# A change to a kernel

A Trainium2 kernel in raw Bass. Each change is traced through the code before it is run; then its result is given, and at the end why.

## The inputs

From the reference program:

~~~python
kernel_name = 'mk_seq_preln_d1_jaxref_r8_5503c7'
~~~

The reference program's inputs, by name, type and shape:

~~~text
L0_attn_x: float32 [8, 512, 256]
L0_attn_Wq: float32 [256, 256]
L0_attn_Wk: float32 [256, 256]
L0_attn_Wv: float32 [256, 256]
L0_attn_Wo: float32 [256, 256]
L0_attn_lambda_q1: float32 [8]
L0_attn_lambda_k1: float32 [8]
L0_attn_lambda_q2: float32 [8]
L0_attn_lambda_k2: float32 [8]
L0_attn_gamma: float32 [16]
L0_ffn_w1: float32 [682, 256]
L0_ffn_w3: float32 [682, 256]
L0_ffn_w2: float32 [256, 682]
~~~

## The kernel

This version passes the check below. Parts that the changes do not touch are left out, as marked.

~~~python
from contextlib import ExitStack
import numpy as np
import concourse.bass as bass
from concourse import mybir
F32, BF16, F16 = mybir.dt.float32, mybir.dt.bfloat16, mybir.dt.float16
ALU = mybir.AluOpType
ACT = mybir.ActivationFunctionType
AX = mybir.AxisListType
B, T, E = 8, 512, 256
H, HD = 16, 8
VD = 2 * HD
P = 128
NT = T // P
EC = E // P
HIDDEN = int(2 * E * 4 / 3)
HB = 114
NB = -(-HIDDEN // HB)
HPAD = HB * NB
QUADS = 2 * H // 4
SLOTS = 8
ROWS = 32
BLOCK = ROWS // (HD // 2)
SHIFT_ROW = 6
MAX_ROWS = 32
LAMBDA_INIT = 0.8 - 0.6 * float(np.exp(-0.3 * 12))
EPS = 1e-5
ROOT_VD = float(VD) ** 0.5
SQUARE_MAX = 2.0 ** 62 * (1 - 2.0 ** -20)
MEAN_MAX = 2.0 ** 124 * (1 - 2.0 ** -18)
SCALE = HD ** -0.5
HALF_SUM = 2.0 ** 15
ROW_SUM = 2.0 ** 9
SHIFT_UNIT = 2.0 ** 14
SECOND_SCALE = 2.0 ** -12
FLOOR = 1e-30
PASSES = ((0, 0), (0, 1), (1, 0))
Q_BLOCKS = ((0, 1, 2), (2, 1, 1))
K_BLOCKS = ((0, 2, 2), (1, 1, 1))
PV_SLOTS = (0, 2, 4, 6)
TILES = 16 * QUADS
AHEAD = 18
JOBS = {}
def _place(t, *job):
    JOBS.setdefault(t, []).append(job)
X1T_LAG = 2
AT_LAG = 2
X1T_AT = (6, 8)
QK_AT = (11, 13, 15, 19)
AT_AT = (17, 18)
OP_AT = (21, 23)
X2T_AT = (30, 32)
A_AT = (35, 39, 45, 49, 53, 59)
B_AT = (37, 43, 47, 51, 55, 61)
DN_AT = (3, 5, 7, 27)
V_AT = (29, 31)
LN1_AT = (0, 2, 3)
LN2_AT = (24, 27, 27)
ROPE_AT = {14: (0, 6), 22: (6, 10), 31: (10, 14), 37: (14, 16)}
OUT_AT = {3: 0, 11: 1, 19: 2, 32: 3, 38: 4, 43: 5, 51: 6, 59: 7}
CAST_AT = {21: (0, 1), 35: (2, 3)}
# ... lines 61 to 78 left out
LAST_JOBS = {}
# ... lines 80 to 83 left out
def jobs_at(t, i):
    return (LAST_JOBS if i == B else JOBS).get(t, ())
ORDER = [job for t in sorted(JOBS) for job in JOBS[t]]
HELD = {"S": 1.0, "ST": 0.9, "OT": 1.5, "MT": 1.4, "X1T": 2.5, "QK": 1.4, "V": 1.4, "AT": 2.5, "OP": 2.5, "X2T": 2.5, "A": 2.5,
# ... lines 88 to 102 left out
BANK = _banks()
PRE_USED = {("X1T", c): c for c in range(EC)} | {("QK", j): 2 + j for j in range(4)} | {("V", h): 6 + h for h in range(2)}
POST_USED = ({("AT", n): n for n in range(2)} | {("OP", n): 2 + n for n in range(2)} | {("X2T", n): 4 + n for n in range(2)}
             | {("A", m): 6 + 2 * m for m in range(NB)} | {("B", m): 7 + 2 * m for m in range(NB)})
NPRE, NPOST = len(PRE_USED), len(POST_USED)
def job_batch(cat, name, k, i):
    if cat == "pre":
        return i + 1, k
    if cat == "post":
        return i - 1, k
    if cat == "down":
        return i - 2, k
    if name == "OT":
        return (i, k - 2) if k >= 2 else (i - 1, k + 6)
    return (i, k + 1) if k < 7 else (i + 1, 0)
def wait(eng, sem, value):
    if value > 0:
        eng.wait_ge(sem, value)
def build(nc, x, wqk, wv, wo, w1, w3, w2, rope, ident_in, pads, lam_in, gamma_in, out):
    with ExitStack() as ctx:
        def sb(name, shape, dt):
            return ctx.enter_context(nc.sbuf_tensor(name, shape, dt))
        def pb(name, shape, dt):
            return ctx.enter_context(nc.psum_tensor(name, shape, dt))
        def sem(name):
            return ctx.enter_context(nc.semaphore(name))
        scratch = [nc.dram_tensor(f"stack_{s}", [2 * H, ROWS, T], F16).ap() for s in "qk"]
        ident = sb("ident", [P, P], F32)
        identh = sb("identh", [P, P], F16)
        ones = sb("ones", [P, P], F32)
        minus_half = sb("minus_half", [P, 8], F32)
        eps = sb("eps", [P, 8], F32)
        wqk_parts = sb("wqk_parts", [P, 2, EC, 4, P], F16)
        wv_parts = sb("wv_parts", [P, 2, EC, E], F16)
        wo_parts = sb("wo_parts", [P, 2, EC, E], F16)
        unscale = sb("unscale", [P, 4], F32)
        upscale = sb("upscale", [P, 4], F32)
        qk_l1 = sb("qk_l1", [P, 2], F32)
        exp_scale = sb("exp_scale", [P, 1], F32)
        t13 = sb("t13", [P, 2, EC, HPAD], F16)
        t2 = sb("t2", [HB, NB, E], F16)
        cos_sin = sb("cos_sin", [P, 2, T], F32)
        gcol = sb("gcol", [P, 3], F32)
        o_scale = sb("o_scale", [P, 1], F32)
        lam_v = sb("lam_v", [P, 4, HD], F32)
        lam_p = sb("lam_p", [P, 2, HD], F32)
        lam_s = sb("lam_s", [P, 2], F32)
        lam_e = sb("lam_e", [P, 2], F32)
        neg_lam = sb("neg_lam", [P, 1], F32)
        abs_sums = sb("abs_sums", [P, 5], F32)
        scales = sb("scales", [P, 3], F32)
        half = sb("half", [P, 3], F32)
        neg_half = sb("neg_half", [P, 3], F32)
        s13 = sb("s13", [P, 1], F32)
        out_scale = sb("out_scale", [P, 1], F32)
        q_stack = sb("q_stack", [P, QUADS, T], F16)
        k_stack = sb("k_stack", [P, QUADS, T], F16)
        probs = sb("probs", [P, 2, NT, 4, T], F32)
        v_sb = sb("v_sb", [P, 2, NT, H, VD + 1], F32)
        x_pre = sb("x_pre", [P, NT, E], F32)
        x_res = sb("x_res", [P, NT, E], F32)
        x1n = sb("x1n", [P, NT, E], F32)
        g = x1n[0:HB].rearrange("p (a n) e -> p a (n e)", a=2)
        xhT = sb("xhT", [P, 2, EC, T], F16)
        raw = sb("raw", [P, 4, T], F32)
        roped_even = sb("roped_even", [P, 2, T], F32)
        rope_tmp = sb("rope_tmp", [P, T], F32)
        parts = sb("parts", [P, 2, 2, 2, T], F16)
        row_max = sb("row_max", [P, 2, NT, 4], F32)
        max_scaled = sb("max_scaled", [P, NT, 4], F32)
        max_parts = sb("max_parts", [P, 4, 2, NT], F16)
        max_rows = sb("max_rows", [MAX_ROWS, 2, P], F16)
        o_sb = sb("o_sb", [P, T], F32)
        o_recip = sb("o_recip", [P, NT, 4], F32)
        o_scaled = sb("o_scaled", [P, 2, NT, 4, VD], F32)
        o_diff = sb("o_diff", [P, NT, 2, VD], F32)
        o_sq = sb("o_sq", [P, NT, 2, VD], F32)
        o_sum = sb("o_sum", [P, 8, VD // 2], F32)
        o_ms = sb("o_ms", [P, 8], F32)
        o_in = sb("o_in", [P, 8], F32)
        o_rms = sb("o_rms", [P, 8], F32)
        o_rms_in = sb("o_rms_in", [P, 8], F32)
        attn = sb("attn", [P, NT, E], F32)
        attnT = sb("attnT", [P, EC, T], F32)
        attn_parts = attnT[:, :, :].rearrange("p c t -> p (c t)").bitcast(F16).rearrange("p (a c t) -> p a c t", a=2, c=EC)
        x2 = sb("x2", [P, 2, NT, E], F32)
        x2n = attnT[:, :, :].rearrange("p c (n e) -> p (c n) e", e=E)
        stats = [sb(f"stats{n}", [P, NT, 6], F32) for n in (1, 2)]
        mean_var = [sb(f"mean_var{n}", [P, NT, 2], F32) for n in (1, 2)]
        var_eps = [sb(f"var_eps{n}", [P, NT], F32) for n in (1, 2)]
        neg_mean = [sb(f"neg_mean{n}", [P, NT], F32) for n in (1, 2)]
        rstd = [sb(f"rstd{n}", [P, NT], F32) for n in (1, 2)]
        x2T = sb("x2T", [P, 2, EC, T], F16)
        th = x_res[0:HB].rearrange("p (a n) e -> p a (n e)", a=2)
        gate = sb("gate", [HB, T], F32)
        gT = sb("gT", [HB, 2, NB, T], F16)
        late = probs[:, 1].rearrange("p c s t -> p (c s t)")
        w13_raw = late[:, 0:2 * EC * HPAD].rearrange("p (w c h) -> p w c h", w=2, c=EC)
        w2_raw = late[0:HB, 2 * EC * HPAD:2 * EC * HPAD + NB * E].rearrange("p (m e) -> p m e", m=NB)
        below = late[:, 2 * EC * HPAD + NB * E:2 * EC * HPAD + NB * E + NB * E]
        raw_at = 2 * EC * HPAD + 2 * NB * E
        wqk_raw = late[:, raw_at:raw_at + EC * 4 * P].rearrange("p (c j m) -> p c j m", c=EC, j=4)
        wv_raw = late[:, raw_at + EC * 4 * P:raw_at + EC * 4 * P + EC * E].rearrange("p (c e) -> p c e", c=EC)
        wo_raw = late[:, raw_at + EC * 4 * P + EC * E:raw_at + EC * 4 * P + 2 * EC * E].rearrange("p (c e) -> p c e", c=EC)
        banks = [pb(f"bank{n}", [P, T], F32) for n in range(7)]
        o_bank = pb("o_bank", [P, T], F32)
        ld_x = sem("ld_x")
        ld_xres = sem("ld_xres")
        ld_w = {n: sem(f"ld_{n}") for n in ("ident", "qk", "rope", "vo", "tern", "small", "pads")}
        scr_written = sem("scr_written")
        stack_loaded = [sem(f"stack_loaded{q}") for q in range(QUADS)]
        shift_loaded = [sem(f"shift_loaded{n}") for n in range(2)]
        out_stored = [sem(f"out_stored{n}") for n in range(2)]
        consts = sem("consts")
        abs_done = sem("abs_done")
# ... lines 218 to 261 left out
        QK_READY = 2
        OUT_STEPS = 9
        CASTS, ROPE = 4, 16
        def rope_count(b, n):
            return ROPE * (b - 1) + 2 + n
# ... lines 267 to 280 left out
        def max_slot(m, j):
            return 2 * (1 - m % 2) + j
        def runs(cat, name, k, att, pre, post, down):
            if cat == "pre":
                return pre
            if cat == "post":
                return post
            if cat == "down":
                return down
            if name == "OT":
                return att if k >= 2 else post
            return att if k < 7 else pre
        def bank_number(name, n, b):
            if b == B - 1 and name == "X2T":
                return n
            if b == B - 1 and name in ("A", "B"):
                return 2 + (2 * n + "AB".index(name)) % 5
            return BANK[name, n]
        def job_bank(name, n, b):
            return banks[bank_number(name, n, b)]
        x_v = x.rearrange("b (n p) e -> b p n e", p=P)
        out_v = out.rearrange("b (n p) e -> b p n e", p=P)
        block = ctx.enter_context(nc.Block())
        @block.sync
        def _(sp):
            def load_x(b, dst, done):
                sp.dma_start(dst[:, :, :], x_v[b]).then_inc(done, 16)
            def write_part(side, part):
                rows = scratch[side].rearrange("h (f c a) t -> (h f) c (a t)", c=BLOCK // 2, a=2)
                first, step, count = (Q_BLOCKS, K_BLOCKS)[side][part]
                src = parts[:, side, part].rearrange("p a t -> p (a t)")
                sp.dma_start(rows[:, first:first + step * (count - 1) + 1:step],
                             src.unsqueeze(1).to_broadcast([P, count, 2 * T])).then_inc(scr_written, 16)
            def write_parts(side, b):
                if side == 0:
                    for q in range(QUADS):
                        wait(sp, stack_loaded[q], 32 * b)
                sp.wait_ge(rope_step, rope_count(b, 8 if side == 0 else 16))
                for part in range(2):
                    write_part(side, part)
            def load_stack(b, q):
                if q == 0:
                    sp.wait_ge(scr_written, 64 * b + 64)
                if q == QUADS - 1:
                    wait(sp, st_ready, 128 * b)
                for side, dst in enumerate((q_stack, k_stack)):
                    src = scratch[side].rearrange("(g s) r t -> g (s r) t", s=4)
                    sp.dma_start(dst[:, q, :], src[q]).then_inc(stack_loaded[q], 16)
            def load_shift(b, q):
                sp.wait_ge(mt_used, 8 * b + q + 1)
                for slot in range(4):
                    row = ROWS * slot + SHIFT_ROW
                    sp.dma_start(q_stack[row:row + 2, q, :],
                                 max_rows[8 * slot:8 * slot + 8, q % 2, :]).then_inc(shift_loaded[q % 2], 16)
            def iteration(i, att, pre, post, down):
                if pre and not post:
                    sp.wait_ge(ln_out[0], 4)
                if pre:
                    load_x(i + 1, x_pre, ld_x)
                if att and post:
                    load_stack(i, 7)
                if post:
                    wait(sp, post_used, NPOST * (i - 1))
                    load_x(i - 1, x_res, ld_xres)
                for k in range(QUADS):
                    if down and k == 4:
                        sp.wait_ge(down_used, NT * (i - 1))
                        sp.dma_start(out_v[i - 2], x2[:, i % 2, :, :]).then_inc(out_stored[i % 2], 16)
                    if att and k < 7:
                        load_shift(i, k + 1)
                    if pre:
                        if k == 3:
                            write_parts(0, i + 1)
                        if k == 4:
                            write_parts(1, i + 1)
                            for q in range(4):
                                load_stack(i + 1, q)
                        if k == 5:
                            load_stack(i + 1, 4)
                        if k == 6:
                            load_stack(i + 1, 5)
                        if k == 7:
                            load_shift(i + 1, 0)
                if pre:
                    load_stack(i + 1, 6)
            load_x(0, x_pre, ld_x)
            sp.dma_start(ident[:, :], ident_in).then_inc(ld_w["ident"], 16)
            sp.dma_start(wqk_raw, wqk.rearrange("(c p) j m -> p c j m", p=P)).then_inc(ld_w["qk"], 16)
            sp.dma_start(cos_sin[:, :, :], rope.rearrange("a p t -> p a t")).then_inc(ld_w["rope"], 16)
            sp.dma_start(lam_v[:, :, :], lam_in.partition_broadcast(P)).then_inc(ld_w["small"], 16)
            sp.dma_start(gcol[:, :], gamma_in).then_inc(ld_w["small"], 16)
            for w, src in enumerate((w1, w3)):
                sp.dma_start(w13_raw[:, w], src.rearrange("(c p) h -> p c h", p=P)).then_inc(ld_w["tern"], 16)
            sp.dma_start(w2_raw, w2.rearrange("(m p) e -> p m e", p=HB)).then_inc(ld_w["tern"], 16)
            sp.dma_start(wv_raw, wv.rearrange("(c p) e -> p c e", p=P)).then_inc(ld_w["vo"], 16)
            sp.dma_start(wo_raw, wo.rearrange("(c p) e -> p c e", p=P)).then_inc(ld_w["vo"], 16)
            for side in range(2):
                spare = scratch[side].rearrange("h (f r) t -> h f (r t)", r=BLOCK)[:, :, SHIFT_ROW * T:]
                sp.dma_start(spare, pads[side:side + 1].to_broadcast([2 * H, HD // 2, (BLOCK - SHIFT_ROW) * T])
                             ).then_inc(ld_w["pads"], 16)
            for done, value, side, part in ((cast_done, 2, 0, 0), (cast_done, 4, 1, 0), (rope_step, 2, 0, 1),
                                            (first_rope, 14, 1, 1)):
                sp.wait_ge(done, value)
                write_part(side, part)
            sp.wait_ge(ld_w["pads"], 32)
            for q in range(QUADS):
                load_stack(0, q)
            load_shift(0, 0)
            iteration(0, True, True, False, False)
            iteration(1, True, True, True, False)
            for i in range(2, B - 1):
                iteration(i, True, True, True, True)
            iteration(B - 1, True, False, True, True)
            iteration(B, False, False, True, True)
            iteration(B + 1, False, False, False, True)
            for n in range(2):
                sp.wait_ge(out_stored[n], 16 * (B // 2))
        @block.tensor
        def _(pe):
            last_on_bank = {}
            def take_bank(name, n, b):
                x = bank_number(name, job_slot.get((name, n), n), b)
                if x in last_on_bank:
                    used, value = released(*last_on_bank[x])
                    wait(pe, used, value)
                last_on_bank[x] = (name, n, b)
                return banks[x]
            job_slot = {("OT", q): (q + 2) % 8 for q in range(8)} | {("MT", q): (q - 1) % 8 for q in range(8)}
            def transposed_scores(b, q, m):
                if m == 0:
                    sem_q = shift_loaded[q % 2]
                    pe.wait_ge(sem_q, 256 * b + 64 * (q // 2) + 64)
                chunk, pair = m // 2, m % 2
                for j in range(2):
                    bank = take_bank("ST", 16 * q + 2 * m + j, b)
                    rows = slice(ROWS * (2 * pair + j), ROWS * (2 * pair + j) + ROWS)
                    pe.matmul(bank[:, :], k_stack[rows, q, chunk * P:chunk * P + P],
                              q_stack[rows, q, :], start=True, stop=True).then_inc(st_ready, 1)
            def scores(b, q, m):
                if m == 0:
                    pe.wait_ge(stack_loaded[q], 32 * b + 32)
                tile = m // 2
                for j in range(2):
                    bank = take_bank("S", 16 * q + 2 * m + j, b)
                    rows = slice(ROWS * max_slot(m, j), ROWS * max_slot(m, j) + ROWS)
                    pe.matmul(bank[:, :], q_stack[rows, q, tile * P:tile * P + P],
                              k_stack[rows, q, :], start=True, stop=True).then_inc(s_ready, 1)
            def values(b, q, c):
                pe.wait_ge(exp_done, 128 * b + 16 * q + 4 * c + 4)
                if q == 0 and c == 0:
                    pe.wait_ge(pre_used, NPRE * b + NPRE)
                if c == 0:
                    wait(pe, o_copied, 8 * b + q)
                for slot in range(4):
                    head = 2 * q + slot // 2
                    mm = pe.matmul(o_bank[32 * slot:32 * slot + VD + 1, :], v_sb[:, b % 2, c, head, :],
                                   probs[:, q % 2, c, slot, :], start=(c == 0), stop=(c == NT - 1))
                mm.then_inc(pv_done, 1)
            def transpose_tiles(d, src, idn):
                for n in range(NT):
                    t = pe.transpose(d[:, n * P:n * P + P], src(n), idn)
                return t
            def dense(name, n, b):
                d = take_bank(name, n, b)
                if name == "X1T":
                    pe.wait_ge(ln_out[0], 4 * b + 4)
                    transpose_tiles(d, lambda t: x1n[:, t, n * P:n * P + P], ident[:, :]).then_inc(pre_ready, 1)
                elif name == "QK":
                    pe.wait_ge(pre_used, NPRE * b + QK_READY)
                    for c in range(EC):
                        for w, a in PASSES:
                            mm = pe.matmul(d[:, :], wqk_parts[:, w, c, n, :], xhT[:, a, c, :],
                                           start=(c == 0 and (w, a) == PASSES[0]), stop=(c == EC - 1 and (w, a) == PASSES[-1]))
                    mm.then_inc(pre_ready, 1)
                elif name == "V":
                    for t in range(2 * n, 2 * n + 2):
                        for c in range(EC):
                            for w, a in PASSES:
                                mm = pe.matmul(d[:, (t % 2) * E:(t % 2) * E + E], xhT[:, a, c, t * P:t * P + P],
                                               wv_parts[:, w, c, :], start=(c == 0 and (w, a) == PASSES[0]),
                                               stop=(c == EC - 1 and (w, a) == PASSES[-1]))
                    mm.then_inc(pre_ready, 1)
                elif name == "MT":
                    pe.wait_ge(max_split, 8 * b + n + 1)
                    d16 = d[:, :].bitcast(F16)
                    pe.transpose(d16[0:MAX_ROWS, 0:P], max_parts[:, :, :, :].rearrange("p s x n -> p (s x n)"),
                                 identh[:, :]).then_inc(mt_ready, 1)
                elif name == "OT":
                    pe.wait_ge(o_copied, 8 * b + n + 1)
                    transpose_tiles(d, lambda t: o_sb[:, t * P:t * P + P], ident[:, :]).then_inc(ot_ready, 1)
                elif name == "AT":
                    pe.wait_ge(o_norm, 8 * b + 8)
                    transpose_tiles(d, lambda t: attn[:, t, n * P:n * P + P], ident[:, :]).then_inc(post_ready, 1)
                elif name == "OP":
                    pe.wait_ge(post_used, NPOST * b + POST_USED["AT", 1] + 1)
                    for t in range(2 * n, 2 * n + 2):
                        for c in range(EC):
                            for w, a in PASSES:
                                mm = pe.matmul(d[:, (t % 2) * E:(t % 2) * E + E], attn_parts[:, a, c, t * P:t * P + P],
                                               wo_parts[:, w, c, :], start=(c == 0 and (w, a) == PASSES[0]),
                                               stop=(c == EC - 1 and (w, a) == PASSES[-1]))
                    mm.then_inc(post_ready, 1)
                elif name == "X2T":
                    pe.wait_ge(ln_out[1], 4 * b + 4)
                    transpose_tiles(d, lambda t: x2n[:, t, n * P:n * P + P], ident[:, :]).then_inc(post_ready, 1)
                elif name in "AB":
                    pe.wait_ge(post_used, NPOST * b + POST_USED["X2T", 1] + 1)
                    for c in range(EC):
                        for part in range(2):
                            mm = pe.matmul(d[0:HB, :], t13[:, "AB".index(name), c, n * HB:n * HB + HB],
                                           x2T[:, part, c, :], start=(c == 0 and part == 0),
                                           stop=(c == EC - 1 and part == 1))
                    mm.then_inc(post_ready, 1)
                elif name == "DN":
                    for m in range(NB):
                        if n == 0:
                            pe.wait_ge(glo_done, NB * b + m + 1)
                        for part in range(2):
                            mm = pe.matmul(d[:, 0:E], gT[:, part, m, n * P:n * P + P], t2[:, m, :],
                                           start=(m == 0 and part == 0), stop=(m == NB - 1 and part == 1))
                    mm.then_inc(down_ready, 1)
            def iteration(i, att, pre, post, down):
                for t in range(8 * QUADS):
                    k, m = t // 8, t % 8
                    u = t + AHEAD
                    if u < 8 * QUADS and att:
                        scores(i, u // 8, u % 8)
                    if u >= 8 * QUADS and pre:
                        scores(i + 1, u // 8 - QUADS, u % 8)
                    if att:
                        transposed_scores(i, k, m)
                    if m in PV_SLOTS and (att if k else post):
                        values(*((i, k - 1) if k else (i - 1, QUADS - 1)), PV_SLOTS.index(m))
                    for cat, name, n in jobs_at(t, i):
                        if runs(cat, name, n, att, pre, post, down):
                            b, q = job_batch(cat, name, n, i)
                            dense(name, q, b)
# ... lines 518 to 536 left out
            dense("MT", 0, 0)
            for u in range(SLOTS, AHEAD):
                scores(0, u // 8, u % 8)
            iteration(0, True, True, False, False)
            pe.wait_ge(vo_split, 4)
            pe.wait_ge(ternary, 3)
            iteration(1, True, True, True, False)
            for i in range(2, B - 1):
                iteration(i, True, True, True, True)
            iteration(B - 1, True, False, True, True)
            iteration(B, False, False, True, True)
            iteration(B + 1, False, False, False, True)
        @block.scalar
        def _(act):
            def exps(b, q, m):
                chunk, pair = m // 2, m % 2
                for j in range(2):
                    n = 2 * m + j
                    act.wait_ge(st_ready, 128 * b + 16 * q + n + 1)
                    act.activation(probs[:, q % 2, chunk, 2 * pair + j, :], banks[BANK["ST", 16 * q + n]][:, :], ACT.Exp,
                                   scale=exp_unit).then_inc(exp_done, 1)
            def copy_x1T(b, c):
                act.wait_ge(pre_ready, NPRE * b + PRE_USED["X1T", c] + 1)
                act.copy(xhT[:, 0, c, :], banks[BANK["X1T", c]][:, :]).then_inc(xh_high, 1)
            def copy_raw(b, j):
                act.wait_ge(pre_ready, NPRE * b + PRE_USED["QK", j] + 1)
                if b > 0:
                    act.wait_ge(rope_step, rope_count(b, 0))
                act.copy(raw[:, j, :], banks[BANK["QK", j]][:, :]).then_inc(pre_used, 1)
            def copy_v(b, h):
                act.wait_ge(pre_ready, NPRE * b + PRE_USED["V", h] + 1)
                wait(act, pv_done, 32 * (b - 1))
                act.activation(v_sb[:, b % 2, 2 * h:2 * h + 2, :, 0:VD],
                               banks[BANK["V", h]][:, :].rearrange("p (n h e) -> p n h e", n=2, h=H), ACT.Copy,
                               scale=unscale[:, 0:1]).then_inc(pre_used, 1)
            def copy_o(b, q):
                act.wait_ge(pv_done, 32 * b + 4 * q + 4)
                wait(act, ot_ready, 8 * b + q)
                if b == 0 and q == 0:
                    act.wait_ge(lam_done, 3)
                act.activation(o_sb[:, :], o_bank[:, :], ACT.Copy, scale=o_scale[:, 0:1]).then_inc(o_copied, 1)
            def copy_max_rows(b, q):
                act.wait_ge(mt_ready, 8 * b + q + 1)
                if q >= 2:
                    act.wait_ge(shift_loaded[q % 2], 256 * b + 64 * (q // 2))
                else:
                    wait(act, shift_loaded[q % 2], 256 * b)
                d16 = banks[BANK["MT", (q - 1) % 8]][:, :].bitcast(F16)
                act.copy(max_rows[:, q % 2, :], d16[0:MAX_ROWS, 0:P]).then_inc(mt_used, 1)
            def cast_part(b, n):
                side, a = n // 2, n % 2
                src = roped_even[:, side, :] if a == 0 else raw[:, 2 * side + 1, :]
                if n == 0:
                    wait(act, scr_written, 64 * b)
                if b == 0:
                    act.wait_ge(first_rope, 6 * side + 6)
                else:
                    act.wait_ge(rope_step, rope_count(b, 8 * side + 6))
                act.copy(parts[:, side, 0, a, :], src).then_inc(cast_done, 1)
            def copy_attnT(b, c):
                act.wait_ge(post_ready, NPOST * b + POST_USED["AT", c] + 1)
                act.copy(attn_parts[:, 0, c, :], banks[BANK["AT", c]][:, :]).then_inc(attn_high, 1)
            def x2_high(b, c):
                act.wait_ge(post_ready, NPOST * b + POST_USED["X2T", c] + 1)
                act.copy(x2T[:, 0, c, :], job_bank("X2T", c, b)[:, :]).then_inc(x2h_done, 1)
            def tanh(b, m):
                act.wait_ge(post_ready, NPOST * b + POST_USED["A", m] + 1)
                if m >= 2:
                    act.wait_ge(post_used, NPOST * b + POST_USED["A", m - 2] + 1)
                act.activation(th[:, m % 2, :], job_bank("A", m, b)[0:HB, :], ACT.Tanh,
                               scale=half[0:HB, 0:1]).then_inc(tanh_done, 1)
            def g_high(b, m):
                act.wait_ge(post_used, NPOST * b + POST_USED["B", m] + 1)
                act.copy(gT[:, 0, m, :], g[:, m % 2, :]).then_inc(ghi_done, 1)
            def iteration(i, att, pre, post, down):
                for t in range(8 * QUADS):
                    k, m = t // 8, t % 8
                    if m == 3 and (att if k < 7 else pre):
                        copy_max_rows(*job_batch("att", "MT", k, i))
                    if m == 7 and (att if k else post):
                        copy_o(*((i, k - 1) if k else (i - 1, QUADS - 1)))
                    for cat, name, n in jobs_at(t - 1, i):
                        if not runs(cat, name, n, att, pre, post, down):
                            continue
                        if name == "X1T":
                            copy_x1T(i + 1, n)
                        elif name == "QK":
                            copy_raw(i + 1, n)
                        elif name == "V":
                            copy_v(i + 1, n)
                        elif name == "AT":
                            copy_attnT(i - 1, n)
                        elif name == "X2T":
                            x2_high(i - 1, n)
                        elif name == "A":
                            tanh(i - 1, n)
                    if att:
                        if t == SLOTS and i == 0:
                            act.wait_ge(ternary, 3)
                            act.wait_ge(vo_split, 4)
                        exps(i, k, m)
                    if pre:
                        for n in CAST_AT.get(t, ()):
                            cast_part(i + 1, n)
                    for cat, name, n in jobs_at(t - 1, i):
                        if name == "B" and post:
                            g_high(i - 1, n)
# ... lines 644 to 668 left out
        def _(dve):
            def row_maxima(b, q, m):
                if m == 0:
                    wait(dve, max_split, 8 * b + q - 1)
                for j in range(2):
                    dve.wait_ge(s_ready, 128 * b + 16 * q + 2 * m + j + 1)
                    dve.tensor_reduce(row_max[:, q % 2, m // 2, max_slot(m, j):max_slot(m, j) + 1], banks[BANK["S", 16 * q + 2 * m + j]][:, :], AX.X,
                                      ALU.max).then_inc(s_used, 1)
            def o_view(q):
                return banks[BANK["OT", (q + 2) % 8]][:, :].rearrange("p (n s e) -> p n s e", n=NT, s=4)
            def out_recip(b, q):
                dve.wait_ge(ot_ready, 8 * b + q + 1)
                wait(dve, ot_used, 8 * b + q)
                dve.reciprocal(o_recip[:, :, :], o_view(q)[:, :, :, VD]).then_inc(o_recip_done, 1)
            def out_scale_heads(b, q):
                dve.wait_ge(o_recip_done, 8 * b + q + 1)
                wait(dve, o_step, OUT_STEPS * (8 * b + q - 2) + 1)
                dve.tensor_tensor(o_scaled[:, q % 2], o_view(q)[:, :, :, 0:VD],
                                  o_recip[:, :, :].unsqueeze(3).to_broadcast([P, NT, 4, VD]), ALU.mult).then_inc(ot_used, 1)
            def ln_stats(s, src, b, tiles=range(NT)):
                for n in tiles:
                    dve.bn_stats(stats[s][:, n, :], src[:, n, :]).then_inc(ln_step[s], 1)
            def ln_stats_written(s, b):
                wait(dve, ln_out[s], 4 * b)
                dve.wait_ge(ln_step[s], 8 * b + 4)
            def ln_aggregate(s, b):
                for n in range(NT):
                    dve.bn_aggr(mean_var[s][:, n, :], stats[s][:, n, :]).then_inc(ln_step[s], 1)
            def xh_low(b, c):
                dve.wait_ge(xh_high, 2 * b + c + 1)
                dve.tensor_tensor(xhT[:, 1, c, :], banks[BANK["X1T", c]][:, :], xhT[:, 0, c, :],
                                  ALU.subtract).then_inc(pre_used, 1)
            def attn_low(b, c):
                dve.wait_ge(attn_high, 2 * b + c + 1)
                dve.tensor_tensor(attn_parts[:, 1, c, :], banks[BANK["AT", c]][:, :], attn_parts[:, 0, c, :],
                                  ALU.subtract).then_inc(post_used, 1)
            def residual(b, h):
                dve.wait_ge(post_ready, NPOST * b + POST_USED["OP", h] + 1)
                if h == 0:
                    dve.wait_ge(ld_xres, 16 * b + 16)
                    wait(dve, out_stored[b % 2], 16 * (b // 2))
                dve.scalar_tensor_tensor(out=x2[:, b % 2, 2 * h:2 * h + 2, :],
                                         in0=banks[BANK["OP", h]][:, :].rearrange("p (n e) -> p n e", n=2),
                                         scalar=unscale[:, 1:2], in1=x_res[:, 2 * h:2 * h + 2, :], op0=ALU.mult,
                                         op1=ALU.add).then_inc(post_used, 1)
            def x2_low(b, c):
                dve.wait_ge(x2h_done, 2 * b + c + 1)
                dve.tensor_tensor(x2T[:, 1, c, :], job_bank("X2T", c, b)[:, :], x2T[:, 0, c, :],
                                  ALU.subtract).then_inc(post_used, 1)
            def gate_a(b, m):
                dve.wait_ge(post_used, NPOST * b + POST_USED["A", m])
                dve.wait_ge(tanh_done, NB * b + m + 1)
                dve.scalar_tensor_tensor(out=gate[:, :], in0=th[:, m % 2, :], scalar=1.0,
                                         in1=job_bank("A", m, b)[0:HB, :], op0=ALU.add,
                                         op1=ALU.mult).then_inc(post_used, 1)
            def gate_b(b, m):
                dve.wait_ge(post_used, NPOST * b + POST_USED["A", m] + 1)
                dve.wait_ge(post_ready, NPOST * b + POST_USED["B", m] + 1)
                wait(dve, glo_done, NB * b + max(m - 1, 0))
                dve.scalar_tensor_tensor(out=g[:, m % 2, :], in0=gate[:, :], scalar=0.125,
                                         in1=job_bank("B", m, b)[0:HB, :], op0=ALU.mult,
                                         op1=ALU.mult).then_inc(post_used, 1)
            def finish(b, n):
                dve.wait_ge(down_ready, NT * b + n + 1)
                dve.scalar_tensor_tensor(out=x2[:, b % 2, n, :], in0=banks[BANK["DN", n]][:, 0:E], scalar=out_scale[:, 0:1],
                                         in1=x2[:, b % 2, n, :], op0=ALU.mult, op1=ALU.add).then_inc(down_used, 1)
            def iteration(i, att, pre, post, down):
                for t in range(8 * QUADS):
                    k, m = t // 8, t % 8
                    if m == 2 and (att if k >= 2 else post):
                        out_recip(*job_batch("att", "OT", k, i))
                        out_scale_heads(*job_batch("att", "OT", k, i))
                    if pre:
                        if t == LN1_AT[0]:
                            dve.wait_ge(ld_x, 16 * (i + 1) + 16)
                        if LN1_AT[0] <= t < LN1_AT[0] + 2:
                            ln_stats(0, x_pre, i + 1, [2 * (t - LN1_AT[0]), 2 * (t - LN1_AT[0]) + 1])
                        if t == LN1_AT[1]:
                            ln_aggregate(0, i + 1)
                        for cat, name, n in jobs_at(t - X1T_LAG, i):
                            if name == "X1T":
                                xh_low(i + 1, n)
                    if post:
                        for cat, name, n in jobs_at(t - AT_LAG, i):
                            if name == "AT":
                                attn_low(i - 1, n)
                        for h in range(2):
                            if t == OP_AT[h] + 2:
                                residual(i - 1, h)
                            if t == OP_AT[h] + 3:
                                dve.wait_ge(post_used, NPOST * (i - 1) + POST_USED["OP", h] + 1)
                                ln_stats(1, x2[:, (i - 1) % 2], i - 1, [2 * h, 2 * h + 1])
                        if t == LN2_AT[1]:
                            ln_aggregate(1, i - 1)
                        for cat, name, n in jobs_at(t - 2, i):
                            if name == "X2T":
                                x2_low(i - 1, n)
                            if name == "A":
                                gate_a(i - 1, n)
                        for cat, name, n in jobs_at(t - 1, i):
                            if name == "B":
                                gate_b(i - 1, n)
                    if down:
                        for cat, name, n in jobs_at(t - 2, i):
                            if name == "DN":
                                finish(i - 2, n)
                    if t == LN1_AT[1] - 1 and pre:
                        ln_stats_written(0, i + 1)
                    if t == LN2_AT[1] - 1 and post:
                        ln_stats_written(1, i - 1)
                    u = t + AHEAD
                    if u < 8 * QUADS and att:
                        row_maxima(i, u // 8, u % 8)
                    if u >= 8 * QUADS and pre:
                        row_maxima(i + 1, u // 8 - QUADS, u % 8)
# ... lines 784 to 799 left out
            dve.tensor_reduce(lam_s[:, :], lam_p[:, :, :], AX.X, ALU.add).then_inc(lam_sum, 1)
            def split_high(rawv, high, n, done):
                dve.tensor_scalar(high, rawv, upscale[:, n:n + 1], None, ALU.mult).then_inc(done, 1)
            def split_low(rawv, high, low, n, done):
                dve.scalar_tensor_tensor(out=low, in0=rawv, scalar=upscale[:, n:n + 1], in1=high, op0=ALU.mult,
                                         op1=ALU.subtract).then_inc(done, 1)
            for c in range(EC):
# ... lines 807 to 817 left out
            for side in range(2):
                rawv, high, low = (v[:, :, 2 * side:2 * side + 2, :] for v in (wqk_raw, wqk_parts[:, 0], wqk_parts[:, 1]))
                split_high(rawv, high, 2 + side, qk_split)
                dve.wait_ge(qk_split, 2 * side + 1)
                split_low(rawv, high, low, 2 + side, qk_split)
            dve.wait_ge(ld_w["vo"], 32)
            for c in range(EC):
# ... lines 825 to 880 left out
            for w, (rawv, dst) in enumerate(((w13_raw[:, 0].rearrange("p c h -> p (c h)"), t13[:, 0].rearrange("p c h -> p (c h)")),
                                             (w13_raw[:, 1].rearrange("p c h -> p (c h)"), t13[:, 1].rearrange("p c h -> p (c h)")),
                                             (w2_raw.rearrange("p m e -> p (m e)"), t2[:, :, :].rearrange("p m e -> p (m e)")))):
                rows, n = rawv.shape
                wait(dve, ternary, w)
                dve.tensor_scalar(below[0:rows, 0:n], rawv, neg_half[0:rows, w:w + 1], None, ALU.is_lt).then_inc(setup, 1)
                dve.wait_ge(setup, 6 + w)
# ... lines 888 to 900 left out
            iteration(B - 1, True, False, True, True)
            iteration(B, False, False, True, True)
            iteration(B + 1, False, False, False, True)
        @block.gpsimd
        def _(pool):
            def rope_ops(b, first, last):
                for n in range(first, last):
                    pool.wait_ge(rope_step, rope_count(b, n))
                    rotate_and_split(b, n)
            def rotate_and_split(b, n):
                cos, sin = cos_sin[:, 0, :], cos_sin[:, 1, :]
                for side, base in ((0, 0), (1, 8)):
                    even, odd, rot = raw[:, 2 * side, :], raw[:, 2 * side + 1, :], roped_even[:, side, :]
                    if n == base:
                        pool.wait_ge(pre_used, NPRE * b + PRE_USED["QK", 2 * side + 1] + 1)
                        return pool.tensor_tensor(rot, even, cos, ALU.mult).then_inc(rope_step, 1)
                    if n == base + 1:
                        return pool.tensor_tensor(rope_tmp[:, :], odd, sin, ALU.mult).then_inc(rope_step, 1)
                    if n == base + 2:
                        return pool.tensor_tensor(rot, rot, rope_tmp[:, :], ALU.subtract).then_inc(rope_step, 1)
                    if n == base + 3:
                        return pool.tensor_tensor(even, even, sin, ALU.mult).then_inc(rope_step, 1)
                    if n == base + 4:
                        return pool.tensor_tensor(odd, odd, cos, ALU.mult).then_inc(rope_step, 1)
                    if n == base + 5:
                        return pool.tensor_tensor(odd, even, odd, ALU.add).then_inc(rope_step, 1)
                side, a = n // 8, n % 2
                v = roped_even[:, side, :] if a == 0 else raw[:, 2 * side + 1, :]
                pool.wait_ge(cast_done, CASTS * b + 2 * side + a + 1)
                pool.tensor_tensor(parts[:, side, 1, a, :], v, parts[:, side, 0, a, :], ALU.subtract).then_inc(rope_step, 1)
            def layer_norm(s, src, dst, b):
                pool.wait_ge(ln_step[s], 8 * b + 8)
                pool.tensor_tensor(var_eps[s][:, :], mean_var[s][:, :, 1], eps[:, 0:NT], ALU.add).then_inc(ln_center[s], 1)
                pool.tensor_scalar(neg_mean[s][:, :], mean_var[s][:, :, 0], -1.0, None, ALU.mult).then_inc(ln_center[s], 1)
                pool.wait_ge(ln_center[s], 2 * b + 2)
                pool.tensor_tensor(rstd[s][:, :], var_eps[s][:, :], minus_half[:, 0:NT], ALU.pow).then_inc(ln_rstd[s], 1)
                if s == 0:
                    wait(pool, pre_ready, NPRE * (b - 1) + 2)
                    wait(pool, glo_done, NB * (b - 2))
                pool.wait_ge(ln_rstd[s], b + 1)
                for n in range(NT):
                    pool.tensor_scalar(dst[:, n, :], src[:, n, :], neg_mean[s][:, n:n + 1], rstd[s][:, n:n + 1],
                                       ALU.add, ALU.mult).then_inc(ln_out[s], 1)
            def split_maxima(b, q):
                high, low = (max_parts[:, :, x, :].rearrange("p s n -> p n s") for x in range(2))
                pool.wait_ge(s_used, 128 * b + 16 * q + 16)
                wait(pool, mt_ready, 8 * b + q)
                pool.tensor_scalar(max_scaled[:, :, :], row_max[:, q % 2], -1.0 / SHIFT_UNIT, None, ALU.mult).then_inc(max_hi, 1)
                pool.tensor_scalar(high, row_max[:, q % 2], -1.0 / SHIFT_UNIT, None, ALU.mult).then_inc(max_hi, 1)
                pool.wait_ge(max_hi, 16 * b + 2 * q + 2)
                pool.tensor_tensor(low, max_scaled[:, :, :], high, ALU.subtract).then_inc(max_split, 1)
            def out_normalise(b, q):
                step = OUT_STEPS * (8 * b + q)
                heads = o_scaled[:, q % 2].rearrange("p n (a j) e -> p n a j e", j=2)
                squares = o_sq[:, :, :, :].rearrange("p n a e -> p (n a) e")
                wait(pool, o_norm, 8 * b + q)
                pool.wait_ge(ot_used, 8 * b + q + 1)
                pool.tensor_tensor(o_diff[:, :, :, :], heads[:, :, :, 0], heads[:, :, :, 1], ALU.add).then_inc(o_step, 1)
                pool.wait_ge(o_step, step + 1)
                pool.tensor_scalar(o_sq[:, :, :, :], o_diff[:, :, :, :], SQUARE_MAX, -SQUARE_MAX, ALU.min,
                                   ALU.max).then_inc(o_step, 1)
                pool.wait_ge(o_step, step + 2)
                pool.tensor_tensor(o_sq[:, :, :, :], o_sq[:, :, :, :], o_sq[:, :, :, :], ALU.mult).then_inc(o_step, 1)
                pool.wait_ge(o_step, step + 3)
                pool.tensor_tensor(o_sum[:, :, :], squares[:, :, 0:8], squares[:, :, 8:16], ALU.add).then_inc(o_step, 1)
                pool.wait_ge(o_step, step + 4)
                pool.tensor_tensor(o_sum[:, :, 0:4], o_sum[:, :, 0:4], o_sum[:, :, 4:8], ALU.add).then_inc(o_step, 1)
                pool.wait_ge(o_step, step + 5)
                pool.tensor_tensor(o_sum[:, :, 0:2], o_sum[:, :, 0:2], o_sum[:, :, 2:4], ALU.add).then_inc(o_step, 1)
                pool.wait_ge(o_step, step + 6)
                pool.tensor_tensor(o_sum[:, :, 0], o_sum[:, :, 0], o_sum[:, :, 1], ALU.add).then_inc(o_step, 1)
                pool.wait_ge(o_step, step + 7)
                pool.tensor_tensor(o_ms[:, :], o_sum[:, :, 0], eps[:, :], ALU.add).then_inc(o_step, 1)
                pool.wait_ge(o_step, step + 8)
                pool.tensor_tensor(o_rms[:, :], o_ms[:, :], minus_half[:, :], ALU.pow).then_inc(o_step, 1)
                pool.tensor_scalar(o_in[:, :], o_ms[:, :], MEAN_MAX, ROOT_VD, ALU.is_lt, ALU.mult).then_inc(o_masked, 1)
                pool.wait_ge(o_step, step + 9)
                pool.wait_ge(o_masked, 8 * b + q + 1)
                pool.tensor_tensor(o_rms_in[:, :], o_rms[:, :], o_in[:, :], ALU.mult).then_inc(o_rms_done, 1)
                if q == 0:
                    wait(pool, post_ready, NPOST * (b - 1) + POST_USED["AT", 1] + 1)
                pool.wait_ge(o_rms_done, 8 * b + q + 1)
                pool.tensor_tensor(attn[:, :, q * 2 * VD:(q + 1) * 2 * VD].rearrange("p n (a e) -> p n a e", a=2),
                                   o_diff[:, :, :, :],
                                   o_rms_in[:, :].rearrange("p (n a) -> p n a", a=2).unsqueeze(3).to_broadcast([P, NT, 2, VD]),
                                   ALU.mult).then_inc(o_norm, 1)
            def g_low(b, m):
                pool.wait_ge(ghi_done, NB * b + m + 1)
                pool.tensor_tensor(gT[:, 1, m, :], g[:, m % 2, :], gT[:, 0, m, :], ALU.subtract).then_inc(glo_done, 1)
            def iteration(i, att, pre, post, down):
                for t in range(8 * QUADS):
                    k = t // 8
                    if t % 8 == 6 and (att if k < 6 else pre):
                        split_maxima(*((i, k + 2) if k < 6 else (i + 1, k - 6)))
                    if pre and t == LN1_AT[2]:
                        layer_norm(0, x_pre, x1n, i + 1)
                    if post and t == LN2_AT[2]:
                        layer_norm(1, x2[:, (i - 1) % 2], x2n, i - 1)
                    if pre and t in ROPE_AT:
                        rope_ops(i + 1, *ROPE_AT[t])
                    if t in OUT_AT and (att if OUT_AT[t] >= 2 else post):
                        out_normalise(*job_batch("att", "OT", OUT_AT[t], i))
                    for cat, name, n in jobs_at(t - 2, i):
                        if name == "B" and post:
                            g_low(i - 1, n)
# ... lines 1006 to 1020 left out
def rope_tables():
    angle = (1.0 / np.float32(1250) ** np.linspace(0.0, 1.0, HD // 2, dtype=np.float32)).astype(np.float32)
    freqs = np.arange(T, dtype=np.float32)[:, None] * angle
    rows = np.tile(freqs.T, (2 * H, 1)).astype(np.float32)
    return np.stack([np.cos(rows), np.sin(rows)]).astype(np.float32)
def kernel(**inputs):
# ... lines 1027 to 1029 left out
    def rotary_pairs(w):
        return w.reshape(2 * H, HD // 2, 2, E).transpose(3, 2, 0, 1).reshape(E, 2, P)
    def pad_hidden(w):
        return np.concatenate([w, np.zeros((HPAD - HIDDEN,) + w.shape[1:], w.dtype)])
    slot, row = np.arange(P) // 32, np.arange(P) % 32
    of_lambda = np.where((slot % 2 == 1) & (row < VD), SECOND_SCALE, 0.0).astype(np.float32)
    of_one = np.where(slot % 2 == 0, 1.0, np.where(row < VD, 0.0, SECOND_SCALE)).astype(np.float32)
    pads = np.zeros((2, HD // 2, BLOCK - SHIFT_ROW, T), np.float16)
    pads[1, 0, 0:2] = SHIFT_UNIT
    pads = pads.reshape(2, HD // 2, -1)
    arrays = {
# ... lines 1041 to 1046 left out
        "gamma": np.stack([np.tile(a["L0_attn_gamma"], P // VD), of_lambda, of_one], axis=1),
# ... lines 1048 to 1050 left out
    args = [nc.dram_tensor(k, v.shape, mybir.dt.from_np(v.dtype), kind="ExternalInput").ap() for k, v in arrays.items()]
    out = nc.dram_tensor("out", (B, T, E), F32, kind="ExternalOutput").ap()
# ... lines 1053 to 1056 left out
~~~

## The check

Each version is built for the chip and then run in the instruction-level simulator with its race detector on. The run must end, and the outputs must be finite and agree with the reference within bounds. A version can fail by a data race, a semaphore race, a deadlock, NaN or inf, wrong values, a read of memory that it has not written, or a refusal by the build. The simulator fills memory that was never written with NaN and refuses most reads of bytes that still belong to an earlier tile.

## Change 1, to the kernel above

~~~diff
--- before.py
+++ after.py
@@ -170,7 +170,7 @@
         parts = sb("parts", [P, 2, 2, 2, T], F16)
         row_max = sb("row_max", [P, 2, NT, 4], F32)
         max_scaled = sb("max_scaled", [P, NT, 4], F32)
-        max_parts = sb("max_parts", [P, 4, 2, NT], F16)
+        max_parts = sb("max_parts", [P, 2, 4, NT], F16)
         max_rows = sb("max_rows", [MAX_ROWS, 2, P], F16)
         o_sb = sb("o_sb", [P, T], F32)
         o_recip = sb("o_recip", [P, NT, 4], F32)
@@ -328,10 +328,9 @@
                     sp.dma_start(dst[:, q, :], src[q]).then_inc(stack_loaded[q], 16)
             def load_shift(b, q):
                 sp.wait_ge(mt_used, 8 * b + q + 1)
-                for slot in range(4):
-                    row = ROWS * slot + SHIFT_ROW
-                    sp.dma_start(q_stack[row:row + 2, q, :],
-                                 max_rows[8 * slot:8 * slot + 8, q % 2, :]).then_inc(shift_loaded[q % 2], 16)
+                for x in range(2):
+                    sp.dma_start(q_stack[SHIFT_ROW + x:P:ROWS, q, :],
+                                 max_rows[16 * x:16 * x + 16, q % 2, :]).then_inc(shift_loaded[q % 2], 16)
             def iteration(i, att, pre, post, down):
                 if pre and not post:
                     sp.wait_ge(ln_out[0], 4)
@@ -409,7 +408,7 @@
             def transposed_scores(b, q, m):
                 if m == 0:
                     sem_q = shift_loaded[q % 2]
-                    pe.wait_ge(sem_q, 256 * b + 64 * (q // 2) + 64)
+                    pe.wait_ge(sem_q, 128 * b + 32 * (q // 2) + 32)
                 chunk, pair = m // 2, m % 2
                 for j in range(2):
                     bank = take_bank("ST", 16 * q + 2 * m + j, b)
@@ -463,7 +462,7 @@
                 elif name == "MT":
                     pe.wait_ge(max_split, 8 * b + n + 1)
                     d16 = d[:, :].bitcast(F16)
-                    pe.transpose(d16[0:MAX_ROWS, 0:P], max_parts[:, :, :, :].rearrange("p s x n -> p (s x n)"),
+                    pe.transpose(d16[0:MAX_ROWS, 0:P], max_parts[:, :, :, :].rearrange("p x s n -> p (x s n)"),
                                  identh[:, :]).then_inc(mt_ready, 1)
                 elif name == "OT":
                     pe.wait_ge(o_copied, 8 * b + n + 1)
@@ -578,9 +577,9 @@
             def copy_max_rows(b, q):
                 act.wait_ge(mt_ready, 8 * b + q + 1)
                 if q >= 2:
-                    act.wait_ge(shift_loaded[q % 2], 256 * b + 64 * (q // 2))
+                    act.wait_ge(shift_loaded[q % 2], 128 * b + 32 * (q // 2))
                 else:
-                    wait(act, shift_loaded[q % 2], 256 * b)
+                    wait(act, shift_loaded[q % 2], 128 * b)
                 d16 = banks[BANK["MT", (q - 1) % 8]][:, :].bitcast(F16)
                 act.copy(max_rows[:, q % 2, :], d16[0:MAX_ROWS, 0:P]).then_inc(mt_used, 1)
             def cast_part(b, n):
@@ -942,7 +941,7 @@
                     pool.tensor_scalar(dst[:, n, :], src[:, n, :], neg_mean[s][:, n:n + 1], rstd[s][:, n:n + 1],
                                        ALU.add, ALU.mult).then_inc(ln_out[s], 1)
             def split_maxima(b, q):
-                high, low = (max_parts[:, :, x, :].rearrange("p s n -> p n s") for x in range(2))
+                high, low = (max_parts[:, x, :, :].rearrange("p s n -> p n s") for x in range(2))
                 pool.wait_ge(s_used, 128 * b + 16 * q + 16)
                 wait(pool, mt_ready, 8 * b + q)
                 pool.tensor_scalar(max_scaled[:, :, :], row_max[:, q % 2], -1.0 / SHIFT_UNIT, None, ALU.mult).then_inc(max_hi, 1)
~~~

### Trace

**Step 1, the hunks.**
- `max_parts` changes shape from `[P, 4, 2, NT]` to `[P, 2, 4, NT]`, still 32 fp16 per partition.
- `load_shift` issues two DMAs instead of four. Destination: `q_stack[SHIFT_ROW + x:P:ROWS, q, :]`. Source: `max_rows[16 * x:16 * x + 16, q % 2, :]`. Each adds 16 to `shift_loaded[q % 2]`.
- `transposed_scores` waits for `128 * b + 32 * (q // 2) + 32`.
- The "MT" transpose flattens `"p x s n -> p (x s n)"`.
- `copy_max_rows` waits for `128 * b + 32 * (q // 2)`, or `128 * b` when q < 2.
- `split_maxima` takes `max_parts[:, x, :, :]` for its high and low views.

**Step 2, the split on Pool.** Does each view still match its operands? `max_parts[:, x, :, :]` is [128, 4, 4], and `"p s n -> p n s"` makes it [128, NT=4, slot=4]. `row_max[:, q % 2]` and `max_scaled` are [128, NT, 4], with the slot last. Element (n, s) lands at column 16x + 4s + n. High fills columns 0 to 15 and low fills 16 to 31, so all 32 are written and the two views do not meet. The low subtraction reads high after `pool.wait_ge(max_hi, 16 * b + 2 * q + 2)`, the count of both preceding operations. Operands are in SBUF, which Pool can access. The next split overwrites the buffer only after `wait(pool, mt_ready, 8 * b + q)`, when the previous transpose has completed.

**Step 3, the transpose.** The buffer is contiguous, so `(x s n)` merges into one step-1 run of 32 columns. Output row r = 16x + 4s + n, with column p holding the value for token n*128 + p. It writes `d16[0:MAX_ROWS, 0:P]`, 32 rows by 128 fp16, as before. The Trainium skill's PSUM page says a 2-byte transpose writes two slots as one word; 128 is even, the step is one and the start is aligned, so each element keeps its address. PE waits for `max_split` at 8b + n + 1, which Pool's last subtraction posts.

**Step 4, the DMA contents.** Do the merged transfers put each row where the score matmul expects it?
- x = 0: destination partitions 6, 38, 70, 102, each 512 elements, 2048 in all. Source rows 0 to 15, each 128 elements, 2048 in all. Rows 0 to 3 are slot 0, n = 0..3, and fill partition 6 in token order. Rows 4 to 7 fill 38, rows 8 to 11 fill 70, rows 12 to 15 fill 102.
- x = 1: destination partitions 7, 39, 71, 103. Source rows 16 to 31, the low parts in the same order.

The old code put row 8s + 4x + n into partition 32s + 6 + x; the values now arrive at exactly the same partitions. The K side has `pads[1, 0, 0:2] = SHIFT_UNIT`, hence rows 6 and 7 of each slot carry the unit. High and low are both multiplied by it and the sum is unchanged. The last partition, 103, is in bounds.

**Step 5, is the stepped destination legal?** Its leading dimension steps 32 partitions and the later dimension steps one element within a partition. The rule that dim 0 must step one row is stated for compute engines. For DMA, the Trainium skill's page on DMA says the partition is taken from dim 0 only and that a non-leading partition step mis-addresses. Here the partition step is in dim 0. The differing shapes, [4, 512] against [16, 128], have equal element counts and flatten in the same order; the 512-element row divides exactly into four 128-element runs. There is no cast, since `max_rows` and `q_stack` are both F16. The DMA is issued on SP with no transpose, and its few descriptors are far below the limit.

**Step 6, the new counts.** Each q adds 2 × 16 = 32, and each parity serves four q's, so a batch adds 128.
- b = 0, q = 0: PE waits for 32, the full load. q = 1: 32 on the other semaphore.
- b = 0, q = 6: 3 × 32 + 32 = 128, all four even loads.
- b = 3, q = 4: 384 + 64 + 32 = 480, which is three batches plus q = 0, 2, 4.
- b = 7, q = 7: 896 + 96 + 32 = 1024, the final value of the odd semaphore.

ACT, before overwriting `max_rows[:, q % 2]`: q = 2, b = 0 waits for 32, the load of q = 0. q = 7, b = 7 waits for 896 + 96 = 992, the load of q = 5. q = 0, b = 1 waits for 128, the load of q = 6 in batch 0. Every value is reachable and full.

**Step 7, can increments of different loads mix?** `load_shift(b, q + 2)` waits for `mt_used` at 8b + q + 3. The ACT copy that posts that first waits until load q on the same semaphore is complete. Only the two DMAs of one q are therefore in flight on a semaphore, and every consumer waits for their sum. An intermediate value is never relied on, as the Trainium skill's DMA page requires.

**Step 8, ordering of the wider destination access.** Each DMA now reaches all four slots at once. Are all score reads of that q finished? `mt_used` for q follows `mt_ready`, which follows `max_split`, which follows `s_used` at 128b + 16q + 16; all sixteen maxima, hence all sixteen score matmuls for that q, have completed. Those matmuls also followed `stack_loaded[q]`, so the stack DMA has landed. PE's `transposed_scores` waits for the full 32 at m = 0 before any of the four slots is read. The two DMAs interleave partitions, {6, 38, 70, 102} against {7, 39, 71, 103}, and share no byte.

**Step 9, reload for the next batch.** `load_stack(i + 1, 0..3)` runs at k = 4, after `load_shift(i, 5)` has waited on `mt_used`. At q = 7 there is `wait(sp, st_ready, 128 * b)`. These waits are not altered, and PE's wait on the full shift load still stands before each score that releases them. Fewer DMAs take nothing from that chain.

**Step 10, unseen parts.** Lines 518 to 536 and 644 to 668 and the bodies of `_banks` and `released` are left out; the finding rests on the printed waits and names.

**Step 11, weighing.** Layout, transpose, transfer and counts change together and agree. The riskiest new access is the interleaved write to `q_stack[SHIFT_ROW + x:P:ROWS, q, :]`; `sp.wait_ge(mt_used, 8 * b + q + 1)` closes it before, and `pe.wait_ge(sem_q, 128 * b + 32 * (q // 2) + 32)` after. The remaining doubt is how the builder and detector handle a stepped partition slice. A pass is to be expected.

Verdict before the run: it passes the check (chance of passing: 88 in 100).

### Result

The version passed the check. It also gave the right result on a Trainium2 chip.

## Why change 1 passed

A near version deadlocked:

~~~text
DeadlockException: Deadlock detected!
simulate(): machine quiescent with 32 timeline(s) still parked — deadlock:
  core 0 I-11893: parked on SemWait { wait: SyncWait { sync_type: semaphore, id: 141, ant_name: Some("s_ready"), wait_mode: sem_ge_imm, wait_value: Some(39), wait_reg: None }, receive_overhead_ns: 7 }
  core 0 I-15036: parked on SemWait { wait: SyncWait { sync_type: semaphore, id: 167, ant_name: Some("ln_step1"), wait_mode: sem_ge_imm, wait_value: Some(16), wait_reg: None }, receive_overhead_ns: 35 }
[cut]
~~~

From that version to this one:

~~~diff
--- before.py
+++ after.py
@@ -409,5 +409,5 @@
                 if m == 0:
                     sem_q = shift_loaded[q % 2]
-                    pe.wait_ge(sem_q, 256 * b + 64 * (q // 2) + 64)
+                    pe.wait_ge(sem_q, 128 * b + 32 * (q // 2) + 32)
                 chunk, pair = m // 2, m % 2
                 for j in range(2):
@@ -578,7 +578,7 @@
                 act.wait_ge(mt_ready, 8 * b + q + 1)
                 if q >= 2:
-                    act.wait_ge(shift_loaded[q % 2], 256 * b + 64 * (q // 2))
+                    act.wait_ge(shift_loaded[q % 2], 128 * b + 32 * (q // 2))
                 else:
-                    wait(act, shift_loaded[q % 2], 256 * b)
+                    wait(act, shift_loaded[q % 2], 128 * b)
                 d16 = banks[BANK["MT", (q - 1) % 8]][:, :].bitcast(F16)
                 act.copy(max_rows[:, q % 2, :], d16[0:MAX_ROWS, 0:P]).then_inc(mt_used, 1)
~~~

The easiest thing to break was the count. `for x in range(2)` issues two DMAs per q, each adding 16, so one q adds 32 and one batch adds 128 per parity. PE's `pe.wait_ge(sem_q, 128 * b + 32 * (q // 2) + 32)` asks for exactly that total, and ACT's `128 * b + 32 * (q // 2)` asks for the load two q's earlier.

The near version had the two DMAs but kept `256 * b + 64 * (q // 2) + 64`. At b = 0, q = 0, PE wanted 64 and only 32 could come. The next load on that semaphore, q = 2, needs `mt_used` at 3, but ACT's copy for q = 2 also waited for 64.

The message fits. PE issues score pairs up to u = 18, which brings `s_ready` to 38, then parks in `transposed_scores`. DVE's next maximum, q = 2, m = 3, j = 0, wants 39. The `ln_step1` wait for 16 is likely Pool's `layer_norm` for batch 1, since DVE never reached the aggregates; the semaphore's naming line is left out. PE's own park is not in the cut message.

The rule, a wait no higher than the increments that can arrive before it, comes from the code.

The trace in hindsight. The forecast was right. Steps 6 and 7 decided it: 32 per q, 480 at b = 3, q = 4, 1024 at the end, 992 for ACT's last copy, and only one q's pair in flight on a semaphore. All of these recount correctly. The result settles the doubt of steps 5 and 11 over the slice stepping by `ROWS`: the build, the simulator and a chip run accepted it with right values. Step 10 names the left-out `_banks` and `released`; no step needed their contents.

To carry over. When a change alters how many DMAs feed a semaphore, recompute the per-load and per-batch totals in every wait on it, both the consumer's and the one guarding the source buffer's reuse. Then check that no later load is needed to reach an earlier wait.
